# A change to a kernel

A Trainium2 kernel in raw Bass. Each change is traced through the code before it is run; then its result is given, and at the end why.

## The inputs

From the reference program:

~~~python
kernel_name = 'mk_metaformer_d1_conv_nchw768_r4_6ead0f'
~~~

The reference program's inputs, by name, type and shape:

~~~text
x: float32 [8, 192, 16, 16]
L0_conv_Wq: float32 [192, 192]
L0_conv_Wk: float32 [192, 192]
L0_conv_Wv: float32 [192, 192]
L0_conv_Wo_w: float32 [192, 192]
L0_conv_Wo_b: float32 [192]
L0_conv_rel_pos_bias: float32 [12, 225]
L0_conv_rel_coords: int32 [64, 64]
L0_ffn_Ws: float32 [192, 9]
L0_ffn_bs: float32 [9]
L0_ffn_W1: float32 [9, 192, 768]
L0_ffn_b1: float32 [9, 768]
L0_ffn_W2: float32 [9, 768, 192]
L0_ffn_b2: float32 [9, 192]
~~~

## The kernel

This version passes the check below. Parts that the changes do not touch are left out, as marked.

~~~python
from contextlib import ExitStack
import concourse.bass as bass
from concourse import mybir
F32 = mybir.dt.float32
F16 = mybir.dt.float16
I32 = mybir.dt.int32
U32 = mybir.dt.uint32
ALU = mybir.AluOpType
ACT = mybir.ActivationFunctionType
AX = mybir.AxisListType.X
B, C, IMG = 8, 192, 16
WS, NH = 8, 12
HD = C // NH
L = WS * WS
T = 128
NT = B * IMG * IMG // T
TPI = IMG * IMG // T
CH = 96
NE, FF = 9, 768
NF = FF // 128
NR = (NT * T + (NE - 1) * (T - 1)) // T
TBL = (2 * WS - 1) ** 2
TH = (TBL + 1) // 2
HG = 4
RG = HG * HD
GW = HG * L
HEAD_GROUPS = (0, 2, 1)
NP = NH // 2
PAIRS = [g * HG // 2 + n for g in HEAD_GROUPS for n in range(HG // 2)]
# ... lines 30 to 33 left out
LC = C - 128
TAIL = 128 - LC
HW = C + LC
XW = HW + C + TAIL
ONE = HW + C
KB = LC + 2
# ... lines 40 to 47 left out
HI, MIX, BIAS, LO = range(4)
X_HI, X_MIX, X_LO, X_BIAS = range(4)
PACKED = ((HI, X_HI, 128), (LO, X_HI, 128), (HI, X_LO, 128), (MIX, X_MIX, 128), (BIAS, X_BIAS, KB))
# ... lines 51 to 58 left out
def build(nc, x, Wq, Wk, Wv, Wo_w, Wo_b, rpb, rel, Ws, bs, W1, b1, W2, b2, out):
    xs = nc.dram_tensor("sorted_tokens", (NE * REG, XW), F16, kind="Internal").ap()
    ys = nc.dram_tensor("sorted_outputs", (NR * T, C), F32, kind="Internal").ap()
    b1_rows = nc.dram_tensor("b1_rows", (2, NE, FF), F16, kind="Internal").ap()
    bias_by_head = nc.dram_tensor("bias_by_head", (NH, L, L), F32, kind="Internal").ap()
    with ExitStack() as whole:
# ... lines 65 to 71 left out
        w1s = sbw("w1s", [128, NE, 4, FF], F16)
        w1stage = sbw("w1stage", [128, 2, FF], F32)
# ... lines 74 to 80 left out
        xhT = sbw("xhT", [128, NT, 4, T], F16)
# ... lines 82 to 101 left out
        stage_2 = experts(nc, locals(), stage_1)
# ... lines 103 to 131 left out
def attention(nc, g):
    (ident, ident16, ones16, w1s, w2s,  x2, xhl, xhT, lg, tri, ltm, eio, kio, jio, xs) = (
        g[n] for n in ("ident", "ident16", "ones16", "w1s", "w2s", "x2", "xhl", "xhT",
# ... lines 135 to 138 left out
    x, Wo_b, rpb, rel, Ws, bs, W1, b1, W2, b2 = (
        g[n] for n in ("x", "Wo_b", "rpb", "rel", "Ws", "bs", "W1", "b1", "W2", "b2"))
# ... lines 141 to 146 left out
    HP = 32
    LG = L // 4
    with ExitStack() as ctx:
# ... lines 150 to 158 left out
        q = sb("q", [128, 2, 2, T], F32)
        ka = sb("ka", [128, 2, 2, HG, L], F32)
        kc = sb("kc", [RG, 2, 2, HG, L], F32)
        v2 = sb("v2", [128, VB, 2, NP, 2, VW], F32)
        sc = sb("sc", [128, SB, NH * L], F32)
        pT = sb("pT", [128, 2, NP, T], F32)
        on = sb("on", [128, C], F32)
        oT = sb("oT", [CH + 1, 2, T], F32)
        xhf = sb("xhf", [128, C], F32)
        bias = sb("bias", [128, NH * L], F32)
        wT = sb("wT", [CH, 2, 3 * C], F32)
        woT = sb("woT", [CH + 1, 2, C], F32)
        ws16 = sb("ws16", [128, 4, NE], F16)
        mask8 = sb("mask8", [128, 2 * HG], F32)
        mask = sb("mask", [128, HG], F32)
        tab16 = sb("tab16", [TH, 2, 2, HP], F16)
        minus_row = sb("minus_row", [128, 1], F32)
        stat = sb("stat", [128, 2, 2, 6], F32)
        mv = sb("mv", [128, 2, 2, 2], F32)
        rstd = sb("rstd", [128, 2, 2], F32)
# ... lines 179 to 185 stand in the diff
        room = xhT[:, :, :, :].rearrange("p t b n -> p (t b n)").bitcast(F32)
        tab = room[0:NH, 0:2 * TH]
        wsr = room[:, 256:256 + 3 * NE].rearrange("p (b e) -> p b e", b=3)
        b2stage = room[:, 512:512 + C]
        b1stage = room[0:NE, 1024:1024 + FF]
        B1_TILE = 8
        b1hl = xhT[0:NE, B1_TILE:, :, :].rearrange("p t b n -> p (t b n)")[:, 0:2 * FF].rearrange(
            "p (a f) -> p a f", a=2)
        w2flat = w2s[:, :, :, :, :].rearrange("p e a f c -> p (e a f c)")
        per_e = 2 * NF * C
        hot = w2flat[0:TH, HOT_E * per_e:HOT_E * per_e + 2 * L * L].rearrange("p (k l m) -> p k l m", k=2, l=L)
        away = sc[:, :, :].rearrange("p s c -> p (s c)").bitcast(F16)[:, 0:2 * HL * L].rearrange(
            "p (i c) -> p i c", i=2)
        bias_rows = pT[:, :, :, :].rearrange("p s n q -> p (s n q)")[:, 0:2 * 8 * L].rearrange(
            "p (b c) -> p b c", b=2)
        watt = w2flat[0:CH, WATT_E * per_e:WATT_E * per_e + 4 * 2 * C * 2].bitcast(F32).rearrange(
            "p (m r c) -> p m r c", m=4, r=2)
        p_x = pb("p_x", 512)
        p_n = pb("p_n", 512)
        p_qk = pb("p_qk", 512)
# ... lines 206 to 210 left out
        idx_loaded = [sem("idx_loaded0"), sem("idx_loaded1")]
        tab_mm = sem("tab_mm")
        small_loaded = sem("small_loaded")
        tab_loaded = sem("tab_loaded")
        w1_loaded = sem("w1_loaded")
        w2_loaded = sem("w2_loaded")
        consts0 = sem("consts0")
        consts = sem("consts")
        dve_consts = sem("dve_consts")
        tails_ready = sem("tails_ready")
        wt_mm = sem("wt_mm")
        wt_kept = sem("wt_kept")
        small_hi = sem("small_hi")
# ... lines 224 to 230 left out
        away_ready = sem("away_ready")
# ... lines 232 to 236 left out
        w1_zeroed = sem("w1_zeroed")
# ... lines 238 to 247 left out
        rstd1 = sem("rstd1")
# ... lines 249 to 292 left out
        ACT_PROGRAM = (("keep_x", 0), ("keep_attendedT", 5), ("keep_values_0", 1), ("split", 0),
                       ("keep_queries", 1), ("keep_xhT", 7), ("exponentials", 3), ("xh_high", 6), ("split", 0),
                       ("keep_normedT", 0), ("weightsT_0", 3))
        DVE_PROGRAM = (("statistics_1", 0), ("choose", 0), ("keep_values_1", 1), ("weightsT_1", 4),
                       ("residual", 5), ("xh", 6), ("normed", 0), ("head_blocks", 1), ("add_bias", 2),
# ... lines 298 to 300 left out
        STEPS = NT + 1 + max(lag for _, lag in ACT_PROGRAM + DVE_PROGRAM)
        QUARTERS = 4 * NE
        FIRST_SPLIT = 2
        STEPS = max(STEPS, FIRST_SPLIT + QUARTERS // 2)
# ... lines 305 to 307 left out
        def score_cols(place):
            return slice(place * GW, (place + 1) * GW)
        def stages(step, program, functions, split):
            by_name = {f.__name__: f for f in functions}
            quarter = 2 * (step - FIRST_SPLIT)
            for name, lag in program:
# ... lines 314 to 317 left out
                elif name in ROUTING:
                    group, rest = divmod(step - ROUTE_STEP, GROUP)
                    if rest == 0 and 0 <= group < NT // GROUP:
                        by_name[name](group)
                elif 0 <= step - lag < NT:
                    by_name[name](step - lag)
# ... lines 324 to 326 left out
            n = t + lags[stage] - lags[other] + (names.index(other) < names.index(stage))
            return max(0, min(n, NT))
        def sync_part(sp):
            def packed(stage, weights, loaded):
                sp.dma_start(stage[:, HI, :], weights[0:128]).then_inc(loaded, 16)
                for half in range(2):
                    sp.dma_start(stage[half * LC:(half + 1) * LC, MIX, :], weights[128:C]).then_inc(loaded, 16)
            def image(b):
                if b >= XI:
                    sp.wait_ge(xT_mm, TPI * (b - XI + 1))
                sp.dma_start(xin[:, b % XI, :, :],
                             x[b].rearrange("(k c) i j -> c k (i j)", k=2)).then_inc(x_loaded[b % XI], 16)
            def bias_to_queries():
                sp.wait_ge(bias_kept, 2)
                for j in range(4):
                    sp.dma_start(bias_by_head[:, j * LG:(j + 1) * LG, :].rearrange("h l m -> h (l m)"),
                                 bias_rows[HP * j:HP * j + NH, :, :].rearrange("h b c -> h (b c)")
                                 ).then_inc(bias_stored, 16)
                sp.wait_ge(bias_stored, 16 * 4)
                for w in range(2):
# ... lines 347 to 360 stand in the diff
                sp.dma_start(wsr[place:place + 1, BIAS, :], bs.unsqueeze(0)).then_inc(small_loaded, 16)
# ... lines 362 to 371 stand in the diff
                    sp.wait_ge(w1_lo, 2 * e)
                packed(w1stage, W1[e], w1_loaded)
                if e >= 1:
                    sp.wait_ge(w2_hi, 2 * e)
                    sp.wait_ge(w2_lo, 2 * e)
                sp.dma_start(w2stage[:, :, :], W2[e].rearrange("(f p) c -> p f c", p=128)).then_inc(w2_loaded, 16)
                if e + 2 < B:
                    image(e + 2)
                if e == 0:
# ... lines 381 to 387 stand in the diff
                        sp.dma_start(w1s[LC + half:LC + half + 1, :, BIAS, :], b1_rows[half:half + 1, :, :]
                                     ).then_inc(b1_stored, 16)
            sp.wait_ge(b1_stored, 16 * 2)
            sp.wait_ge(w1_loaded, 16 * 3 * NE)
            sp.wait_ge(w2_loaded, 16 * NE)
        def gpsimd_part(pool):
            pool.memset(ident[:, :], 0.0).then_inc(consts0, 1)
            pool.memset(ident16[:, :], 0.0).then_inc(consts0, 1)
# ... lines 396 to 404 stand in the diff
            pool.affine_select(out=tri[:, :], in_=tri[:, :], compare_op=ALU.is_gt, fill=0.0, base=0,
                               pattern=[[1, 128]], channel_multiplier=-1).then_inc(consts0, 1)
            pool.affine_select(out=ltm[:, :, :], in_=ltm[:, :, :], compare_op=ALU.is_gt, fill=0.0, base=0,
# ... lines 408 to 417 stand in the diff
            pool.iota(eio[:, :], [[1, NE]], base=0, channel_multiplier=0,
                      allow_small_or_imprecise_dtypes=True).then_inc(consts0, 1)
            pool.iota(kio[:, :], [[T, NT]], base=0, channel_multiplier=0,
                      allow_small_or_imprecise_dtypes=True).then_inc(consts0, 1)
            pool.iota(jio[:, :], [[1, NR]], base=0, channel_multiplier=0,
                      allow_small_or_imprecise_dtypes=True).then_inc(consts0, 1)
# ... lines 424 to 430 stand in the diff
                pool.wait_ge(s_max, t + 1)
                s = sc[:, t % SB, :].rearrange("p (h m) -> p h m", h=NH)
                pool.tensor_tensor(s, s, mx[:, t % 2, :].unsqueeze(2).to_broadcast([128, NH, L]),
                                   ALU.subtract).then_inc(s_sub, 1)
            def inverse_deviation(t, ln, eps, ready, shifted, done):
                r = rstd[:, ln, t % 2:t % 2 + 1]
                pool.wait_ge(ready, t + 1)
                pool.tensor_scalar(r, mv[:, ln, t % 2, 1:2], eps, None, ALU.add).then_inc(shifted, 1)
                pool.wait_ge(shifted, t + 1)
                pool.tensor_tensor(r, r, minus_half[:, :], ALU.pow).then_inc(done, 1)
            def rstd_1(t):
                if t >= 2:
                    pool.wait_ge(xn_ready, t - 1)
                inverse_deviation(t, 0, 1e-6, mv1, rstd1a, rstd1)
            def rstd_2(t):
                if t >= 2:
                    pool.wait_ge(xh_ready, t - 1)
                inverse_deviation(t, 1, 1e-5, mv2, rstd2a, rstd2)
            def xh_low(t):
                pool.wait_ge(xh_hi, t + 1)
                pool.tensor_tensor(xhl[:, t, HW:HW + C], xhf[:, :], xhl[:, t, 0:C], ALU.subtract
                                   ).then_inc(xh_lo, 1)
            def split_low(e, k):
                if k < 2:
                    pool.wait_ge(w1_hi, 2 * e + k + 1)
                    c = slice(k * FF // 2, (k + 1) * FF // 2)
                    pool.tensor_tensor(w1s[:, e, LO, c], w1stage[:, HI, c], w1s[:, e, HI, c], ALU.subtract
                                       ).then_inc(w1_low0, 1)
                    pool.wait_ge(w1_low0, 2 * e + k + 1)
                    if issued:
                        pool.wait_ge(scattered, 16 * len(issued))
                    mix = w1s[LC:128, e, MIX, c]
                    pool.tensor_tensor(mix, w1stage[LC:128, MIX, c], mix, ALU.subtract).then_inc(w1_lo, 1)
                    pool.wait_ge(w1_lo, 2 * e + k + 1)
                else:
                    r = slice((k - 2) * NF // 2, (k - 1) * NF // 2)
                    pool.wait_ge(w2_hi, 2 * e + k - 1)
                    pool.tensor_tensor(w2s[:, e, 1, r, :], w2stage[:, r, :], w2s[:, e, 0, r, :], ALU.subtract
                                       ).then_inc(w2_lo, 1)
            def scatter(t):
                pool.wait_ge(slots_ready, t // GROUP + 1)
                pool.wait_ge(xh_lo, t + 1)
                pool.indirect_dma_start(out=xs, out_offset=bass.IndirectOffsetOnAxis(ap=slot[:, t:t + 1], axis=0),
# ... lines 474 to 480 stand in the diff
        def scalar_part(act, tile):
            for i in range(2):
                act.dma_start(idx[i], rel.rearrange("l m -> (l m)")[i * HL * L:(i + 1) * HL * L].unsqueeze(0)
                              .to_broadcast([128, HL * L])).then_inc(idx_loaded[i], 16)
            def keep_weights():
                for m, bank in enumerate((p_qk, p_v, p_t[0], p_t[1])):
                    act.wait_ge(wt_mm, m + 1)
                    by_half = bank[0:CH, 0:2 * C].rearrange("p (k o) -> p k o", k=2)
                    if m == 1:
                        act.activation(wT[:, :, C:C + RG], by_half[:, :, 128:C], ACT.Copy)
                        act.activation(wT[:, :, C + RG:2 * C], by_half[:, :, 0:128], ACT.Copy).then_inc(wt_kept, 1)
                    else:
                        act.activation(wT[:, :, m * C:(m + 1) * C] if m < 3 else woT[0:CH, :, :], by_half, ACT.Copy
                                       ).then_inc(wt_kept, 1)
            def keep_table():
                act.wait_ge(tab_mm, 1)
                act.activation(tab16[:, :, 0, 0:NH], p_s[0:TH, 0:2 * NH].rearrange("p (k h) -> p k h", k=2), ACT.Copy
                               ).then_inc(small_hi, 1)
            def small_weights():
                act.wait_ge(small_loaded, 16 * 10)
# ... lines 501 to 512 stand in the diff
                    act.activation(bias_rows[:, b, :], bank, ACT.Copy).then_inc(bias_kept, 1)
            def keep_x(t):
                act.wait_ge(xT_mm, t + 1)
                act.activation(x2[:, t, :], p_x[:, 0:C], ACT.Copy).then_inc(x_kept, 1)
            def keep_normedT(t):
                act.wait_ge(xnT_mm, t + 1)
                if t >= 2:
                    act.wait_ge(qk_mm, t - 1)
                    act.wait_ge(v_mm, t - 1)
                act.activation(xnT[:, t % 2, :, :], p_n[0:CH, 0:2 * T].rearrange("p (k n) -> p k n", k=2),
                               ACT.Copy).then_inc(xnT_ready, 1)
            def keep_queries(t):
                act.wait_ge(qk_mm, t + 1)
                if t >= 2:
# ... lines 527 to 534 stand in the diff
                    act.wait_ge(pv_mm, t - VB + 1)
                if t == 0:
                    act.wait_ge(dve_consts, 11)
                act.activation(v2[0:L, t % VB, :, :, 0, 0:HD], values(0), ACT.Copy).then_inc(v_kept[0], 1)
            def exponentials(t):
                act.wait_ge(s_sub, t + 1)
                act.activation(sc[:, t % SB, :], sc[:, t % SB, :], ACT.Exp).then_inc(p_ready, 1)
            def weightsT_0(t):
                act.wait_ge(pT_mm[0], t + 1)
                if t >= 2:
                    act.wait_ge(pv_mm, t - 1)
                act.activation(pT[:, t % 2, 0:3, :], p_t[0][:, 0:3 * T].rearrange("p (n q) -> p n q", n=3), ACT.Copy
                               ).then_inc(pT_kept[0], 1)
            def keep_attendedT(t):
                act.wait_ge(oT_mm, t + 1)
                if t >= 1:
                    act.wait_ge(wo_mm, t)
                act.activation(oT[0:CH, :, :], p_n[0:CH, 0:2 * T].rearrange("p (k n) -> p k n", k=2),
                               ACT.Copy).then_inc(oT_ready, 1)
            def xh_high(t):
                act.wait_ge(xh_ready, t + 1)
                act.activation(xhl[:, t, C:HW], xhf[:, 128:C], ACT.Copy)
                act.activation(xhl[:, t, 0:C], xhf[:, :], ACT.Copy).then_inc(xh_hi, 1)
            def keep_xhT(t):
# ... lines 559 to 566 stand in the diff
                if k < 2:
                    if k == 0:
                        act.wait_ge(w1_loaded, 16 * 3 * (e + 1))
                    c = slice(k * FF // 2, (k + 1) * FF // 2)
                    act.activation(w1stage[:, :, c], w1stage[:, :, c], ACT.Copy, scale=SF).then_inc(w1_scaled, 1)
                    act.wait_ge(w1_scaled, 2 * e + k + 1)
                    act.activation(w1s[0:LC, e, BIAS, c], w1stage[0:LC, MIX, c], ACT.Copy)
                    act.activation(w1s[:, e, HI:MIX + 1, c], w1stage[:, :, c], ACT.Copy).then_inc(w1_hi, 1)
                else:
                    if k == 2:
                        act.wait_ge(w2_loaded, 16 * (e + 1))
                        if e >= HOT_E:
                            act.wait_ge(bias_mm, 1)
                            act.wait_ge(wt_mm, 4)
                    r = slice((k - 2) * NF // 2, (k - 1) * NF // 2)
# ... lines 582 to 593 stand in the diff
                if 0 <= step - DRAIN_STEP < DRAIN:
                    tile(step - DRAIN_STEP)
        def vector_part(dve, tile):
            dve.memset(tab[:, :], 0.0).then_inc(dve_consts, 1)
            dve.memset(wsr[LC:128, BIAS, :], 0.0).then_inc(dve_consts, 1)
            dve.memset(b2stage[:, :], 0.0).then_inc(dve_consts, 1)
            dve.memset(v2[:, 0:2, :, :, :, :], 0.0).then_inc(dve_consts, 1)
            dve.memset(tab16[:, :, :, :], 0.0).then_inc(dve_consts, 1)
            def more_constants():
                dve.memset(v2[:, 2:VB, :, :, :, :], 0.0).then_inc(dve_consts, 1)
                dve.memset(oT[CH:CH + 1, 0, :], 1.0).then_inc(dve_consts, 1)
                dve.wait_ge(dve_consts, 7)
                for h in range(2):
                    for w in range(2):
                        dve.memset(v2[64 * h:64 * h + 64, :, w, :, h, HD], 1.0).then_inc(dve_consts, 1)
            def tails():
                dve.wait_ge(away_ready, 2)
                dve.memset(xhl[:, :, ONE:XW], 0.0).then_inc(tails_ready, 1)
                dve.wait_ge(tails_ready, 1)
                dve.memset(xhl[:, :, ONE:ONE + 2], 1.0).then_inc(tails_ready, 1)
            def table_low():
                dve.wait_ge(small_hi, 1)
                dve.tensor_tensor(tab16[:, :, 1, 0:NH], p_s[0:TH, 0:2 * NH].rearrange("p (k h) -> p k h", k=2),
                                  tab16[:, :, 0, 0:NH], ALU.subtract).then_inc(small_lo, 1)
            def small_weights():
                dve.wait_ge(small_hi, 4)
                dve.wait_ge(consts, 1)
                for lo, src, hi in (
                        (ws16[:, LO, :], wsr[:, HI, :], ws16[:, HI, :]),
                        (ws16[LC:128, MIX, :], wsr[LC:128, MIX, :], ws16[LC:128, MIX, :]),
                        (ws16[LC:LC + 1, BIAS, :], wsr[LC:LC + 1, BIAS, :], ws16[LC:LC + 1, BIAS, :]),
# ... lines 625 to 636 left out
                dve.tensor_scalar(ohc[:, :], pid[:, 0:1].to_broadcast([128, T]), 0.0, None, ALU.is_equal
                                  ).then_inc(ohc_ready, 1)
            def one_hots():
                for i in range(2):
                    dve.wait_ge(away_ready, i + 1)
                    for k in range(2):
                        dve.tensor_scalar(hot[:, k, i * HL:(i + 1) * HL, :].rearrange("p l m -> p (l m)"),
                                          away[0:TH, i, :], float(k * TH), None, ALU.is_equal).then_inc(hot_ready, 1)
            def normed(t):
                dve.wait_ge(rstd1, t + 1)
                if t >= 1:
                    dve.wait_ge(xnT_mm, t)
                dve.scalar_tensor_tensor(out=xn[:, :], in0=x2[:, t, :], scalar=mv[:, 0, t % 2, 0:1],
                                         in1=rstd[:, 0, t % 2:t % 2 + 1].to_broadcast([128, C]),
                                         op0=ALU.subtract, op1=ALU.mult).then_inc(xn_ready, 1)
            def statistics_1(t):
                dve.wait_ge(x_kept, t + 1)
                dve.bn_stats(stat[:, 0, t % 2, :], x2[:, t, :]).then_inc(stat1, 1)
                dve.wait_ge(stat1, t + 1)
                dve.bn_aggr(mv[:, 0, t % 2, :], stat[:, 0, t % 2, :]).then_inc(mv1, 1)
            def head_blocks(t):
# ... lines 658 to 661 left out
                for dst, keys in ((ka, p_qk[:, 2 * T:3 * T]), (kc, p_qk[RG:2 * RG, T:2 * T])):
                    rows = 128 if dst is ka else RG
                    shape = [rows, 2, HG, L]
                    blk = dve.tensor_tensor(
                        dst[:, t % 2, :, :, :],
                        keys.rearrange("p (w m) -> p w m", w=2).unsqueeze(2).to_broadcast(shape),
                        mask[128 - rows:128, :].unsqueeze(1).unsqueeze(3).to_broadcast(shape), ALU.mult)
                blk.then_inc(kbd_ready, 1)
            def keep_values_1(t):
                dve.wait_ge(v_mm, t + 1)
                if t == 0:
                    dve.wait_ge(dve_consts, 11)
# ... lines 674 to 676 left out
            def add_bias(t):
# ... lines 678 to 683 left out
                dve.scalar_tensor_tensor(out=sc[:, t % SB, :], in0=p_s[:, 0:NH * L], scalar=S_SCALE,
                                         in1=bias[:, :], op0=ALU.mult, op1=ALU.add).then_inc(s_biased, 1)
# ... lines 686 to 697 left out
            def normalise(t):
# ... lines 699 to 706 left out
                dve.tensor_tensor(on[:, :].rearrange("p (h d) -> p h d", h=NH), heads[:, :, 0:HD],
                                  rden[:, :].unsqueeze(2).to_broadcast([128, NH, HD]), ALU.mult).then_inc(o_norm, 1)
# ... lines 709 to 716 left out
            def xh(t):
# ... lines 718 to 721 left out
                dve.scalar_tensor_tensor(out=xhf[:, :], in0=x2[:, t, :], scalar=mv[:, 1, t % 2, 0:1],
                                         in1=rstd[:, 1, t % 2:t % 2 + 1].to_broadcast([128, C]),
# ... lines 724 to 734 left out
            def by_expert(column):
                return column.unsqueeze(2).to_broadcast([128, GROUP, NE])
            def over_tiles(row):
                return row.unsqueeze(1).to_broadcast([128, GROUP, NE])
            def choose(group):
                ts = of_group(group)
                top, expert = r16[:, 0, ts], r16[:, 2, ts]
                dve.wait_ge(lg_kept, GROUP * (group + 1))
                dve.wait_ge(route_consts, 4)
                link(dve.tensor_reduce(top, lg[:, ts, :], AX, ALU.max))
                link(dve.tensor_tensor(lg[:, ts, :], lg[:, ts, :], by_expert(top), ALU.subtract))
                link(dve.scalar_tensor_tensor(out=cand[:, ts, :], in0=lg[:, ts, :], scalar=0.0,
                                              in1=over_tiles(eio9[:, :]), op0=ALU.is_ge, op1=ALU.mult))
                link(dve.tensor_reduce(expert, cand[:, ts, :], AX, ALU.min))
                dve.tensor_tensor(oh[:, ts, :], over_tiles(eio9[:, :]), by_expert(expert), ALU.is_equal
                                  ).then_inc(oh_ready, 1)
            def slots(group):
                ts = of_group(group)
                dve.wait_ge(rank_mm, group + 1)
                dve.wait_ge(lg_mm, min(ROUTE_STEP + GROUP * group - 6, NT))
                link(dve.tensor_tensor(cand[:, ts, :],
                                       p_x[:, RANK:RANK + GROUP * NE].rearrange("p (t e) -> p t e", e=NE),
# ... lines 757 to 769 stand in the diff
                if 0 <= step - DRAIN_STEP < DRAIN:
                    tile(step - DRAIN_STEP)
        def tensor_part(pe, hidden, outputs):
            pe.wait_ge(consts, 1)
            def transpose_weights():
                pe.wait_ge(watt_loaded, 16 * 4)
                for m, bank in enumerate((p_qk, p_v, p_t[0], p_t[1])):
                    for k in range(2):
                        for r in range(2):
# ... lines 779 to 784 stand in the diff
                                      ident[0:NH, 0:NH])
                mm.then_inc(tab_mm, 1)
# ... lines 787 to 793 stand in the diff
                            for j in range(4):
                                first = j * LG + b * LG // 2
                                mm = pe.matmul(bank[HP * j:HP * (j + 1), :], tab16[:, k, a, :],
                                               hot[:, k, first:first + LG // 2, :].rearrange("p l m -> p (l m)"),
                                               start=(k == 0 and a == 0), stop=(k == 1 and a == 1))
                mm.then_inc(bias_mm, 1)
            def bank_read(stage, t, readers):
                for other, read, per_tile in readers:
                    n = ahead(stage, t, other)
                    if n >= 1:
                        pe.wait_ge(read, per_tile * n)
            def x_to_tokens(t):
                b = t // TPI
                pe.wait_ge(x_loaded[b % XI], 16 * (b // XI + 1))
                bank_read("x_to_tokens", t, P_X_READ)
                for k in range(2):
                    cols = xin[:, b % XI, k, (t % TPI) * T:(t % TPI + 1) * T]
                    mm = pe.transpose(p_x[:, k * CH:(k + 1) * CH], cols, ident[0:CH, 0:CH])
                mm.then_inc(xT_mm, 1)
            def normed_to_channels(t):
                pe.wait_ge(xn_ready, t + 1)
                bank_read("normed_to_channels", t, P_N_READ)
                for k in range(2):
                    mm = pe.transpose(to_windows(p_n[0:CH, k * T:(k + 1) * T]), xn[:, k * CH:(k + 1) * CH],
                                      ident[:, :])
                mm.then_inc(xnT_mm, 1)
            def project(t):
                pe.wait_ge(xnT_ready, t + 1)
                if t == 0:
                    pe.wait_ge(wt_kept, 4)
                if t >= 1:
                    pe.wait_ge(q_kept, t)
                    pe.wait_ge(kbd_ready, t)
                for c in range(3):
                    for k in range(2):
# ... lines 829 to 836 stand in the diff
                    pe.wait_ge(wt_kept, 4)
                bank_read("project_values", t, P_V_READ)
                by_parity = wT[:, :, 2 * C:3 * C].rearrange("p k (n h d) -> p k h n d", n=NP, h=2)
                for w in range(2):
                    for k in range(2):
                        for h in range(2):
                            mm = pe.matmul(p_v[h * L:(h + 1) * L, w * CH:(w + 1) * CH],
                                           xnT[:, t % 2, k, w * L:(w + 1) * L], by_parity[:, k, h, :, :],
                                           start=(k == 0), stop=(k == 1))
                mm.then_inc(v_mm, 1)
            def scores(t):
                pe.wait_ge(q_kept, t + 1)
                pe.wait_ge(kbd_ready, t + 1)
                if t == 0:
                    pe.wait_ge(bias_kept, 2)
                else:
                    pe.wait_ge(s_biased, t)
                for g, chunk, row, place in ((0, 0, 0, 0), (1, 0, RG, 2), (2, 1, 0, 1)):
                    keys = kc if g == 2 else ka
                    for w in range(2):
                        mm = pe.matmul(p_s[w * L:(w + 1) * L, score_cols(place)],
# ... lines 858 to 873 left out
            def keep_busy(t):
                if t >= 3:
                    pe.wait_ge(pT_kept[1], t - 2)
                for _ in range(3):
                    pe.matmul(p_t[1][:, :], ident16[:, :],
                              ones16[:, :].unsqueeze(1).to_broadcast([128, 4, 128]), start=True, stop=True)
            def attend(t):
# ... lines 881 to 884 left out
                for n, pair in enumerate(PAIRS):
# ... lines 886 to 911 left out
            def ranks(group):
# ... lines 913 to 918 left out
                    pe.matmul(bank[:, d:GROUP, :], ones16[:, :], oh[:, group * GROUP:(group + 1) * GROUP - d, :],
                              start=False, stop=False, skip_group_check=True)
                for t in range(group * GROUP):
                    pe.matmul(bank, ones16[:, :], oh[:, t, :].unsqueeze(1).to_broadcast([128, GROUP, NE]),
                              start=False, stop=False, skip_group_check=True)
                pe.matmul(bank, ones16[:, :], base16[:, :].unsqueeze(1).to_broadcast([128, GROUP, NE]),
                          start=False, stop=True, skip_group_check=True).then_inc(rank_mm, 1)
            def parked_outputs(n):
                if n < DRAIN:
                    outputs(n)
            def logits(t):
                pe.wait_ge(xhT_ready, t + 1)
                bank_read("logits", t, P_X_READ)
                if t == 0:
                    pe.wait_ge(small_lo, 6)
                for n, (w, b, rows) in enumerate(PACKED):
                    mm = pe.matmul(p_x[:, 0:NE], xhT[0:rows, t, b, :], ws16[0:rows, w, :], start=(n == 0),
                                   stop=(n == len(PACKED) - 1))
                mm.then_inc(lg_mm, 1)
            P_X_READ = (("x_to_tokens", x_kept, 1), ("output_projection", x2_ready, 1), ("logits", lg_kept, 1))
# ... lines 939 to 947 stand in the diff
                if 0 <= step - DRAIN_STEP < DRAIN:
                    hidden(step - DRAIN_STEP)
        return dict(sync=sync_part, gpsimd=gpsimd_part, scalar=scalar_part, vector=vector_part, tensor=tensor_part,
                    p_x=p_x, p_n=p_n, p_qk=p_qk, p_v=p_v, p_s=p_s, p_t=p_t, xhT_ready=xhT_ready, lg_kept=lg_kept,
                    w1_hi=w1_hi, w1_lo=w1_lo, w2_hi=w2_hi, w2_lo=w2_lo, b1_stored=b1_stored, ohc_ready=ohc_ready,
                    s_biased=s_biased, pT_kept=pT_kept, o_norm=o_norm, q_kept=q_kept, kbd_ready=kbd_ready,
                    oh_ready=oh_ready, slots_ready=slots_ready, scattered=scattered)
def experts(nc, g, front):
    (ident, ident16, ones16, w1s, w2s,  x2, xhl, xhT, lg, tri, ltm, eio, kio, jio, pmax, omp, slot, etile, xs,
     ys, out) = (
        g[n] for n in ("ident", "ident16", "ones16", "w1s", "w2s", "x2", "xhl", "xhT",
                       "lg", "tri", "ltm", "eio", "kio", "jio", "pmax", "omp", "slot", "etile", "xs", "ys", "out"))
    ohc = g["ohc"]
    LAST_ROW = (NE - 1) * REG + NT * T
    oh, cand, r16, rtile, rpad, void = (g[n] for n in ("oh", "cand", "r16", "rtile", "rpad", "void"))
    b2s, pid, w1stage, w2stage, row = (g[n] for n in ("b2s", "pid", "w1stage", "w2stage", "row"))
    HF = NF // 2
    YB, GB, FB = 4, 7, 4
    FIRST = DRAIN + 4
# ... lines 967 to 976 left out
    def mixes(step):
        first = 3 * (step - MIX_STEP)
        if step < MIX_STEP or step > N:
            return range(0)
        return range(min(first, NT), NT if step == N else min(first + 3, NT))
    with ExitStack() as ctx:
# ... lines 983 to 993 left out
        w1d = sb("w1d", [128, 2, 4, FF], F16)
# ... lines 995 to 1097 left out
        def vector_part(dve):
# ... lines 1099 to 1103 left out
            def by_expert(column):
                return column.unsqueeze(2).to_broadcast([128, NT, NE])
            def over_tiles(row):
                return row.unsqueeze(1).to_broadcast([128, NT, NE])
# ... lines 1108 to 1117 left out
            def tile_counts():
# ... lines 1119 to 1123 left out
                link(dve.tensor_tensor(above, count.unsqueeze(2).to_broadcast([128, NE, NT]),
                                       kio[:, :].unsqueeze(1).to_broadcast([128, NE, NT]), ALU.is_gt))
                link(dve.tensor_reduce(tiles, above, AX, ALU.add))
                before = big[:, 0:NE * NE].rearrange("p (e k) -> p e k", e=NE)
                link(dve.tensor_tensor(before, tiles.unsqueeze(1).to_broadcast([128, NE, NE]), ltm[:, :, :], ALU.mult))
# ... lines 1129 to 1131 left out
            def tile_experts():
                chosen = [128, NR, NE - 1]
                passed = big[:, 0:NR * (NE - 1)].rearrange("p (j e) -> p j e", e=NE - 1)
                link(dve.tensor_tensor(passed, end[:, 1:NE].unsqueeze(1).to_broadcast(chosen),
                                       jio[:, :].unsqueeze(2).to_broadcast(chosen), ALU.is_le))
# ... lines 1137 to 1140 left out
                link(dve.tensor_tensor(passed, passed, tiles[:, 1:NE].unsqueeze(1).to_broadcast(chosen), ALU.mult))
# ... lines 1142 to 1148 left out
            def gather_rows():
                link(dve.scalar_tensor_tensor(out=count, in0=eio[:, :], scalar=-float(REG) / T, in1=first, op0=ALU.mult,
                                              op1=ALU.add))
                link(dve.tensor_tensor(cand[:, :, :], oh[:, :, :], count.unsqueeze(1).to_broadcast([128, NT, NE]),
# ... lines 1153 to 1156 left out
            def weights_1(j):
# ... lines 1158 to 1166 left out
                dve.tensor_copy(w1d[:, j % 2, :, :], w1s[:, e, :, :]).then_inc(w1_copied, 1)
# ... lines 1168 to 1233 left out
        def tensor_part(pe):
            def hidden(n):
# ... lines 1236 to 1247 left out
                if kind == "common":
                    pe.wait_ge(front["xhT_ready"], i + 1)
                    w, xT = w1s[:, 0, :, :], xhT[:, i, :, :]
# ... lines 1251 to 1254 left out
                for f in range(NF):
                    for m, (a, b, rows) in enumerate(PACKED):
# ... lines 1257 to 1261 left out
            def outputs(n):
# ... lines 1263 to 1273 left out
                else:
# ... lines 1275 to 1277 left out
                    w, chosen = w2d[:, i % 2, :, :, :], ohe[:, i:i + 1].to_broadcast([128, T])
                y = p_y[n % 2][:, 0:C]
                pe.matmul(y, chosen, b2s[:, :], start=True, stop=False)
                for f in range(NF):
                    if f % HF == 0:
                        pe.wait_ge(h_lo[f // HF], n + 1)
                    for m, (a, b) in enumerate(PASSES):
# ... lines 1285 to 1319 left out
def kernel(**inputs):
# ... lines 1321 to 1330 left out
    for i, (shape, dtype) in enumerate(_OUTS):
# ... lines 1332 to 1337 left out
~~~

## The check

Each version is built for the chip and then run in the instruction-level simulator with its race detector on. The run must end, and the outputs must be finite and agree with the reference within bounds. A version can fail by a data race, a semaphore race, a deadlock, NaN or inf, wrong values, a read of memory that it has not written, or a refusal by the build. The simulator fills memory that was never written with NaN and refuses most reads of bytes that still belong to an earlier tile.

## Change 1, to the kernel above

~~~diff
--- before.py
+++ after.py
@@ -179,7 +179,6 @@
         minus_half = sb("minus_half", [128, 1], F32)
         mx = sb("mx", [128, 2, NH], F32)
         rden = sb("rden", [128, NH], F32)
-        zeros = xhT[:, NT - 2:, :, :].rearrange("p t b n -> p (t b n)")[:, 0:FF]
         HL = L // 2
         idx = [xhl[:, :, :].rearrange("p t c -> p (t c)")[:, 0:2 * HL * L].bitcast(I32),
             x2[:, :, :].rearrange("p t c -> p (t c)")[:, NT * C - HL * L:NT * C].bitcast(I32)]
@@ -347,14 +346,16 @@
                     sp.dma_start(bias[w * L:(w + 1) * L, :].rearrange("l (h m) -> l h m", h=NH),
                                  bias_by_head.rearrange("h l m -> l h m")).then_inc(bias_ready, 16)
             image(0)
+            sp.wait_ge(dve_consts, 1)
+            for place, g in enumerate(HEAD_GROUPS):
+                sp.dma_start(tab[place * HG:(place + 1) * HG, 0:TBL], rpb[g * HG:(g + 1) * HG, :]
+                             ).then_inc(tab_loaded, 16)
             for m in range(4):
                 sp.dma_start(watt[:, m, :, :],
                              mats[m].rearrange("(r o) c -> o r c", r=2)).then_inc(watt_loaded, 16)
+            image(1)
             sp.dma_start(woT[CH:CH + 1, 0, :], Wo_b.unsqueeze(0)).then_inc(small_loaded, 16)
             sp.wait_ge(dve_consts, 3)
-            for place, g in enumerate(HEAD_GROUPS):
-                sp.dma_start(tab[place * HG:(place + 1) * HG, 0:TBL], rpb[g * HG:(g + 1) * HG, :]
-                             ).then_inc(tab_loaded, 16)
             packed(wsr, Ws, small_loaded)
             sp.dma_start(wsr[0:LC, BIAS, :], Ws[128:C]).then_inc(small_loaded, 16)
             for place in (LC, LC + 1):
@@ -362,10 +363,6 @@
             sp.dma_start(b1stage, b1).then_inc(small_loaded, 16)
             for half in range(2):
                 sp.dma_start(b2stage[half * ER:half * ER + NE, :], b2).then_inc(small_loaded, 16)
-            image(1)
-            sp.wait_ge(consts0, 7)
-            sp.dma_start(w1s[LC:128, :, BIAS, :], zeros[LC:128, :].unsqueeze(1).to_broadcast([128 - LC, NE, FF])
-                         ).then_inc(w1_zeroed, 16)
             for e in range(NE):
                 if e >= 1:
                     sp.wait_ge(w1_hi, 2 * e)
@@ -381,7 +378,7 @@
                     bias_to_queries()
                 if e == 0:
                     sp.wait_ge(small_lo, 6)
-                    sp.wait_ge(w1_zeroed, 16)
+                    sp.wait_ge(w1_zeroed, NE)
                     sp.dma_start(b1_rows.rearrange("a e f -> e a f"), b1hl).then_inc(b1_parked, 16)
                     sp.wait_ge(b1_parked, 16)
                     for half in range(2):
@@ -396,9 +393,8 @@
             pool.memset(tri[:, :], 1.0).then_inc(consts0, 1)
             pool.memset(mask8[:, :], 1.0).then_inc(consts0, 1)
             pool.memset(ltm[:, :, :], 1.0).then_inc(consts0, 1)
-            pool.memset(zeros, 0.0).then_inc(consts0, 1)
             pool.memset(minus_half[:, :], -0.5).then_inc(consts0, 1)
-            pool.wait_ge(consts0, 7)
+            pool.wait_ge(consts0, 6)
             for m in (ident, ident16):
                 pool.affine_select(out=m[:, :], in_=m[:, :], compare_op=ALU.not_equal, fill=1.0, base=0,
                                    pattern=[[-1, 128]], channel_multiplier=1).then_inc(consts0, 1)
@@ -408,10 +404,10 @@
                                pattern=[[1, NE], [-1, NE]], channel_multiplier=0).then_inc(consts0, 1)
             pool.affine_select(out=mask8[:, :], in_=mask8[:, :], compare_op=ALU.is_ge, fill=0.0, base=0,
                                pattern=[[-HD, 2 * HG]], channel_multiplier=1).then_inc(consts0, 1)
-            pool.wait_ge(consts0, 12)
+            pool.wait_ge(consts0, 11)
             pool.affine_select(out=mask8[:, :], in_=mask8[:, :], compare_op=ALU.is_ge, fill=0.0, base=HD - 1,
                                pattern=[[HD, 2 * HG]], channel_multiplier=-1).then_inc(consts0, 1)
-            pool.wait_ge(consts0, 13)
+            pool.wait_ge(consts0, 12)
             pool.tensor_tensor(mask[:, :], mask8[:, 0:HG], mask8[:, HG:2 * HG], ALU.add).then_inc(consts0, 1)
             pool.iota(minus_row[:, :], [[0, 1]], base=0, channel_multiplier=-1,
                       allow_small_or_imprecise_dtypes=True).then_inc(consts0, 1)
@@ -424,7 +420,7 @@
             pool.iota(pid[:, :], [[0, 1]], base=0, channel_multiplier=1,
                       allow_small_or_imprecise_dtypes=True).then_inc(consts0, 1)
             pool.memset(ltm[:, :, 0:1], 0.0).then_inc(consts0, 1)
-            pool.wait_ge(consts0, 19)
+            pool.wait_ge(consts0, 18)
             pool.memset(ones16[:, :], 1.0).then_inc(consts, 1)
             issued = []
             def softmax_shift(t):
@@ -474,7 +470,16 @@
                                         in_=xhl[:, t, :], in_offset=None
                                         ).then_inc(scattered, 16)
                 issued.append(t)
+            def zero_rows(experts):
+                for e in experts:
+                    pool.memset(w1s[LC:128, e, BIAS, :], 0.0).then_inc(w1_zeroed, 1)
+                pool.wait_ge(w1_zeroed, experts[-1] + 1)
+            pool.wait_ge(consts, 1)
+            zero_rows(range(0, 4))
             for step in range(STEPS):
+                if step == 1:
+                    pool.wait_ge(rstd1, 1)
+                    zero_rows(range(4, NE))
                 stages(step, POOL_PROGRAM, (rstd_1, softmax_shift, rstd_2, xh_low, scatter), split_low)
             for t in range(STEPS - 3 * GROUP, NT):
                 scatter(t)
@@ -501,12 +506,11 @@
                 act.activation(ws16[:, HI:BIAS + 1, :], wsr[:, :, :], ACT.Copy, scale=SF).then_inc(small_hi, 1)
                 act.activation(b2s[:, :], b2stage[:, :], ACT.Copy, scale=SF).then_inc(small_hi, 1)
                 act.activation(b1hl[:, 0, :], b1stage, ACT.Copy, scale=SF).then_inc(small_hi, 1)
-            def away_from_row():
+            def away_from_row(i):
                 act.wait_ge(consts, 1)
-                for i in range(2):
-                    act.wait_ge(idx_loaded[i], 16)
-                    act.activation(away[:, i, :], idx[i], ACT.Identity, bias=minus_row[:, 0:1]
-                                   ).then_inc(away_ready, 1)
+                act.wait_ge(idx_loaded[i], 16)
+                act.activation(away[:, i, :], idx[i], ACT.Identity, bias=minus_row[:, 0:1]
+                               ).then_inc(away_ready, 1)
             def keep_bias():
                 act.wait_ge(bias_mm, 1)
                 for b, bank in enumerate(BIAS_BANKS):
@@ -527,8 +531,6 @@
                     act.wait_ge(s_mm, t - 1)
                 act.activation(q[:, t % 2, :, :], p_qk[:, 0:2 * T].rearrange("p (c n) -> p c n", c=2), ACT.Copy
                                ).then_inc(q_kept, 1)
-                if t == 0:
-                    keep_bias()
             def keep_values_0(t):
                 act.wait_ge(v_mm, t + 1)
                 if t >= VB:
@@ -559,8 +561,6 @@
                 act.wait_ge(xhT_mm, t + 1)
                 if t == B1_TILE:
                     act.wait_ge(b1_stored, 16 * 2)
-                if t == NT - 2:
-                    act.wait_ge(w1_zeroed, 16)
                 act.activation(xhT[:, t, :, :], p_n[:, 0:2 * T].bitcast(F16).rearrange("p (b n) -> p b n", b=4),
                                ACT.Copy).then_inc(xhT_ready, 1)
             def split_high(e, k):
@@ -582,12 +582,16 @@
                     act.activation(w2stage[:, r, :], w2stage[:, r, :], ACT.Copy, scale=SF).then_inc(w2_scaled, 1)
                     act.wait_ge(w2_scaled, 2 * e + k - 1)
                     act.activation(w2s[:, e, 0, r, :], w2stage[:, r, :], ACT.Copy).then_inc(w2_hi, 1)
-            away_from_row()
-            for step in range(STEPS):
+            keep_table()
+            keep_x(0)
+            away_from_row(0)
+            keep_normedT(0)
+            away_from_row(1)
+            for step in range(1, STEPS):
                 if step == 1:
                     keep_weights()
-                    keep_table()
-                if step == 3:
+                    keep_bias()
+                if step == 2:
                     small_weights()
                 stages(step, ACT_PROGRAM, (keep_x, keep_normedT, keep_queries, keep_values_0, exponentials, weightsT_0,
                                            keep_attendedT, xh_high, keep_xhT), split_high)
@@ -757,13 +761,15 @@
                                        oh[:, ts, :], ALU.mult))
                 link(dve.tensor_reduce(r16[:, 3, ts], cand[:, ts, :], AX, ALU.add))
                 dve.tensor_copy(slot[:, ts], r16[:, 3, ts]).then_inc(slots_ready, 1)
+            table_low()
+            statistics_1(0)
+            normed(0)
             one_hots()
-            for step in range(STEPS):
+            for step in range(1, STEPS):
                 if step == 1:
-                    table_low()
                     more_constants()
                     tails()
-                if step == 3:
+                if step == 2:
                     small_weights()
                 stages(step, DVE_PROGRAM, (statistics_1, normed, head_blocks, keep_values_1, add_bias, row_max,
                                            weightsT_1, normalise, residual, xh, keep_logits, choose, slots), None)
@@ -779,6 +785,7 @@
                             mm = pe.transpose(bank[0:CH, k * C + r * CH:k * C + (r + 1) * CH],
                                               watt[:, m, r, k * CH:(k + 1) * CH], ident[0:CH, 0:CH])
                     mm.then_inc(wt_mm, 1)
+            def transpose_table():
                 pe.wait_ge(tab_loaded, 16 * 3)
                 for k in range(2):
                     mm = pe.transpose(p_s[0:TH, k * NH:(k + 1) * NH], tab[:, k * TH:(k + 1) * TH],
@@ -787,7 +794,6 @@
             def position_bias():
                 pe.wait_ge(hot_ready, 4)
                 pe.wait_ge(small_lo, 1)
-                pe.wait_ge(wt_kept, 4)
                 for b, bank in enumerate(BIAS_BANKS):
                     for k in range(2):
                         for a in range(2):
@@ -829,8 +835,6 @@
                         mm = pe.matmul(p_qk[:, c * T:(c + 1) * T], wT[:, k, c * 128:(c + 1) * 128], xnT[:, t % 2, k, :],
                                        start=(k == 0), stop=(k == 1))
                 mm.then_inc(qk_mm, 1)
-                if t == 0:
-                    position_bias()
             def project_values(t):
                 pe.wait_ge(xnT_ready, t + 1)
                 if t == 0:
@@ -939,9 +943,11 @@
             P_N_READ = (("normed_to_channels", xnT_ready, 1), ("attended_to_channels", oT_ready, 1),
                         ("xh_to_channels", xhT_ready, 1))
             P_V_READ = (("project_values", v_kept[0], 1), ("project_values", v_kept[1], 1), ("attend", o_norm, 1))
+            transpose_table()
             for step in range(STEPS):
                 if step == 1:
                     transpose_weights()
+                    position_bias()
                 stages(step, PE_PROGRAM, (x_to_tokens, normed_to_channels, project, project_values, scores,
                                           weights_to_keys_0, weights_to_keys_1, attend, keep_busy, attended_to_channels,
                                           output_projection, xh_to_channels, logits, ranks, parked_outputs), None)
~~~

### Trace

1. Hunks in order.
- `zeros` view of `xhT` tiles 14 and 15 goes.
- SP: the `tab` loads move up behind `sp.wait_ge(dve_consts, 1)`; `image(1)` moves up; the DMA zeroing `w1s` BIAS rows goes, with its `consts0` wait.
- SP: `w1_zeroed` threshold 16 becomes `NE`.
- Pool: one memset fewer; `consts0` thresholds 7, 12, 13, 19 become 6, 11, 12, 18.
- Pool: `zero_rows` memsets `w1s[64:128, e, BIAS]`, experts 0-3 before the loop and 4-8 at step 1.
- ACT: `away_from_row(i)` is split; `keep_bias` leaves `keep_queries`; the `w1_zeroed` wait leaves `keep_xhT`; step 0 is written out with `keep_table` first; `small_weights` moves from step 3 to 2.
- DVE: `table_low`, `statistics_1(0)`, `normed(0)` come before `one_hots`; `small_weights` at step 2.
- PE: `transpose_table` before the loop (bank `p_s`); `position_bias` after `transpose_weights`, without its `wt_kept` wait.

2. `consts0` counts. Memsets of `ident`, `ident16`, `tri`, `mask8`, `ltm`, `minus_half` give 6. The affine selects of two identities, `tri`, `ltm`, `mask8` give 11; the second `mask8` select gives 12; `mask` 13, `minus_row` 14, `eio` 15, `kio` 16, `jio` 17, `pid` 18, the final `ltm` memset 19. Every threshold is the old one minus one, matching the one removed increment. The last wait of 18 covers everything through `pid`, with the `ltm` column still outstanding, as 19 of 20 did. The only printed outside wait on `consts0` was SP's, and it leaves with the DMA it guarded.

3. `zero_rows`. LC = 64, so the operand is partitions 64 to 127 of SBUF f16, legal for Pool. ACT's `w1s[0:LC, e, BIAS, c]` covers partitions 0 to 63, so they are disjoint. Nine increments of 1 reach 9, and SP waits for `NE` = 9 before writing rows 64 and 65 from `b1_rows`. Does Pool's `pool.wait_ge(rstd1, 1)` block it at step 1? It needs `rstd_1(0)` issued at step 0; `POOL_PROGRAM` is not printed, but DVE's `normed` has lag 0 and waits on `rstd1`, which fits lag 0. No cycle is shown.

4. SP loads. `tab` is the first DVE memset, and `dve_consts >= 1` covers exactly it. The `wsr` and `b2stage` loads still wait for 3. `small_loaded` gets 1 (`woT`) + 3 + 1 + 2 + 1 + 2 = 10 DMAs, matching `16 * 10`. `tab_loaded` gets 3, matching `16 * 3`. These thresholds close, but the wait of 3 no longer stands before the `tab` loads, so everything downstream of `tab_loaded` now inherits only the first memset. Step 6 uses that.

5. Progress in the new prologue. PE: `consts`, `tab_loaded`, table transposes, `tab_mm`. ACT: `keep_table` gives `small_hi` 1; DVE `table_low` follows. PE `x_to_tokens(0)`, ACT `keep_x(0)`, DVE `statistics_1(0)`, Pool `rstd_1(0)`, DVE `normed(0)`, PE `normed_to_channels(0)`, ACT `keep_normedT(0)`, then `away_from_row(1)`; `one_hots` needs `away_ready` 1 and 2, and both come without needing `one_hots`. At step 1 PE does `transpose_weights`, then `position_bias` waits for `hot_ready` 4 and `small_lo` 1, both reachable; ACT `keep_weights` then `keep_bias` follow the same order. No deadlock in the printed lines.

6. Who else writes `tab16` before `keep_table`? DVE issues
`dve.memset(tab[:, :], 0.0)`, `wsr`, `b2stage`, `v2[:, 0:2...]`, then `dve.memset(tab16[:, :, :, :], 0.0).then_inc(dve_consts, 1)`. The `tab16` memset is therefore increment 5. ACT's write is
`act.wait_ge(tab_mm, 1)` followed by `act.activation(tab16[:, :, 0, 0:NH], ...)`. Both touch partitions 0 to 112, half a = 0, columns 0 to 11: the same bytes.
Question: what puts memset 5 before the activation? Follow `tab_mm` back: PE `transpose_table` waits `consts` (Pool only) and `tab_loaded` 48. SP issued those DMAs after `dve_consts >= 1`, meaning only that memset 1 is done. Pool's instructions before `consts` wait on nothing from DVE. ACT has earlier issued only two `idx` DMAs, with no wait. So the chain reaches DVE's increment 1, and memsets 2 to 5 are outside it.

7. Could the previous order have had the same gap? There `keep_table` ran at step 1, after step 0's `keep_normedT(0)`, which waits `xnT_mm`, which needs `xn_ready` from DVE's `normed(0)`, queued after all five memsets. VectorE's queue is strict FIFO, so that chain covered memset 5. The new order puts `keep_table` before `keep_normedT(0)` and even before `keep_x(0)`, so the cover is lost. The Trainium skill's overview says that engines run in parallel and synchronise only through semaphores, so no order remains between the DVE memset and the ACT write. DMA latency probably makes the memset finish first in time, but that is no ordering. If it were late, it would erase the high table.
`table_low` comes after the memset on DVE, which does not order ACT's write.

8. Remaining places. `keep_table` and `table_low` both read `p_s`, ordered by `small_hi`. `position_bias` overwrites its banks without `wt_kept`; `BIAS_BANKS` is left out. `scores(0)` waits `bias_kept` before writing `p_s`, which points to `p_s`; then `small_lo >= 1` covers both table readers. If it were `p_t`, `keep_weights` would race as well. `keep_x(0)` writes `x2` columns 0 to 191, while `idx[1]` occupies 1024 to 3071: disjoint. `away` lies in `sc`, next written by `add_bias(0)` at step 2, on DVE, ordered behind `one_hots` by the chain `hot_ready`, `bias_mm`, `bias_kept`, `bias_ready`. `b1hl` occupies `xhT` tiles 8 to 10, whose rewrite at tile 8 still waits `b1_stored`. These close except for the unseen bank list.

9. Forecast. The unordered pair on `tab16` exists on every schedule: DVE memset number five against ACT `keep_table`, linked only through `dve_consts >= 1`. It is met in the prologue, before anything else suspect, and the race detector should report it as a data race. The `BIAS_BANKS` doubt ranks behind it and would be the same kind.

Verdict before the run: it fails with a data race (chance of passing: 10 in 100).

### Result

The version failed with a data race.

~~~text
RaceCondition: Single-core race (core 0)
WRITE(tab16) without proper synchronization with prior op WRITE(tab16) which is DVE instruction #5, but this WRITE is only synchronized with DVE instructions through #1.
Prior Instruction I-2237 : DVE Memset out=[dt.uint32@tab16_set:[[64, 113], [1, 64]]] mode=Const constant=0  update:S[dve_consts]++1
Current Instruction I-1241 : ACT Activation wait:S[tab_mm]>=1 out=[dt.float16@tab16_set:[[128, 113], [64, 2], [1, 12]]] in=[dt.float32@p_s_set:[[1024, 113], [1, 24]], 0, 1, 0] func=ActivationFunctionType.Copy  update:S[small_hi]++1
~~~

## Trying a fix

Step 6 found this fault. DVE instruction #5 is the `tab16` memset; the `ACT Activation` waiting on `tab_mm` is `keep_table`, covered through #1 only. The write needs `dve_consts >= 5`; placing that wait in `keep_table` keeps the early `tab` loads.

~~~diff
--- before.py
+++ after.py
@@ -500,4 +500,5 @@
             def keep_table():
                 act.wait_ge(tab_mm, 1)
+                act.wait_ge(dve_consts, 5)
                 act.activation(tab16[:, :, 0, 0:NH], p_s[0:TH, 0:2 * NH].rearrange("p (k h) -> p k h", k=2), ACT.Copy
                                ).then_inc(small_hi, 1)
~~~

The wait covers all five opening memsets, so the `tab16` clear ends before ACT writes the high half. Those memsets wait on nothing, so no cycle arises. Increments 6 to 11 follow them on DVE, so the threshold stays sound. `small_hi` carries the same order to `table_low`. The remaining risk is a second race hidden by this one, chiefly in the unprinted `BIAS_BANKS`, which are likely parts of `p_s`. Chance of passing: 84 in 100.

The patched version passed the check.

The run confirms that waiting for `dve_consts` 5 in `keep_table` removes the race, and that no second fault shows behind it; it was not run on a chip. The patch cures the fault and leaves the change whole. The count of 5 also takes in the `v2` memset in fourth place, because it is queued ahead of the `tab16` memset. The forecast's word on `BIAS_BANKS` was a guess at left-out lines, marked likely.

## Why change 1 failed

A write on one engine must be ordered behind an earlier write of its bytes on another engine, either by a wait whose count includes that writer or by a chain of waits that reaches it or later work ordered behind it; a wait that reaches only an earlier increment of the same engine does not cover the later ones. Before the change the cover was indirect: `keep_normedT(0)` stood ahead of `keep_table` and depended on DVE work queued behind all the opening memsets.

On a chip, engines synchronise only through semaphores (Trainium skill, overview), so a late memset would erase the high half of the table. None of the waits on the path to `keep_table` forbids that order.

The trace in hindsight. Steps 6 and 7 decided it, and both hold: they traced `tab_mm` back to `dve_consts >= 1` and named the exact pair. Recounted: `consts0` 6, 11, 12, 18; `small_loaded` 10 DMAs; `tab_loaded` 3; `w1_zeroed` 9. Step 3 rested on the unprinted `POOL_PROGRAM` and step 8 on the unprinted `BIAS_BANKS`. The patched version keeps both places unchanged, so its run, under the simulator, found no deadlock at `rstd1` and no race from dropping `wt_kept` in `position_bias`. That a late memset would erase the high table was not run.

To carry over. When an instruction is moved ahead of a chain of waits, list the earlier readers and writers of its output and the writers of its inputs, and for each one, on another engine or on its own (matmul pairs on TensorE apart), find a remaining wait, direct or through a chain, or an explicit drain, that covers it. Here a count of 1 covered one memset where the fifth was needed.
